# A change to a kernel

A Trainium2 kernel in raw Bass. Each change is traced through the code before it is run; then its result is given, and at the end why.

## The inputs

The reference program's inputs, by name, type and shape:

~~~text
L0_attn_x: float32 [8, 512, 256]
L0_attn_sf_w: float32 [256, 256]
L0_attn_sf_b: float32 [256]
L0_attn_mask: float32 [256, 256]
L0_attn_wq: float32 [256, 256]
L0_attn_bq: float32 [256]
L0_attn_wk: float32 [256, 256]
L0_attn_bk: float32 [256]
L0_attn_wv: float32 [256, 256]
L0_attn_bv: float32 [256]
L0_attn_wo: float32 [256, 256]
L0_attn_bo: float32 [256]
L0_attn_ff1_w: float32 [1024, 256]
L0_attn_ff1_b: float32 [1024]
L0_attn_ff2_w: float32 [256, 1024]
L0_attn_ff2_b: float32 [256]
L0_attn_g1: float32 [256]
L0_attn_b1: float32 [256]
L0_attn_g2: float32 [256]
L0_attn_b2: float32 [256]
L0_attn_g3: float32 [256]
L0_attn_b3: float32 [256]
L0_ffn_centroids: float32 [8, 256]
L0_ffn_ln_g: float32 [8, 256]
L0_ffn_ln_b: float32 [8, 256]
L0_ffn_w1: float32 [8, 1024, 256]
L0_ffn_b1: float32 [8, 1024]
L0_ffn_w2: float32 [8, 256, 1024]
L0_ffn_b2: float32 [8, 256]
~~~

## The kernel

This version passes the check below. Parts that the changes do not touch are left out, as marked.

~~~python
from contextlib import ExitStack
import concourse.bass as bass
from concourse import mybir
ALU = mybir.AluOpType
ACT = mybir.ActivationFunctionType
AX = mybir.AxisListType
F32 = mybir.dt.float32
BF16 = mybir.dt.bfloat16
I32 = mybir.dt.int32
U32 = mybir.dt.uint32
P = 128
NB, S, H = 8, 512, 256
NT = S // P
KD = H // P
NH, D = 16, 16
FF = 4 * H
FM = FF // P
NG = 4
GPAIRS = NH // 8
STEPS = 9
NE = 8
N_TOK = NB * S
QT = P // 4
NQ = P // QT
PART_ROWS = (slice(0, 2 * QT), slice(2 * QT, 3 * QT), slice(3 * QT, P))
NP = len(PART_ROWS)
PART_OF = (0, 0, 1, 2)
N_SLOT = (N_TOK + NE * (P - 1)) // P
XW = H + 4
EPS = 1e-5
UN, WN, XN, EN = 3, 4, 6, 4
N_CUT = 5
N_EARLY = -(-(N_CUT * S - NE * (P - 1)) // P)
N_FULL = -(-(N_TOK - NE * (P - 1)) // P)
N_MIX = -(-((N_TOK + NE * (QT - 1)) // QT - NQ * N_FULL) // NQ)
N_TILE = N_FULL + N_MIX
N_LATE = N_TILE - N_EARLY
MIXED = {N_EARLY + i: (i + 1) * N_MIX // N_LATE for i in range(N_LATE) if (i + 2) * N_MIX // N_LATE > (i + 1) * N_MIX // N_LATE}
FULL = {j: j - sum(i < j for i in MIXED) for j in range(N_TILE) if j not in MIXED}
assert list(MIXED.values()) == list(range(N_MIX)) and NE <= (NQ - 2) * N_MIX
N_TAB = (N_EARLY, N_FULL - N_EARLY, N_MIX, 2 * N_MIX)
UNIT = (P, P, 2 * QT, QT)
N_MOST = max(N_TAB)
assert N_MOST <= N_SLOT
C_G1, C_B1, C_G2, C_B2, C_G3, C_B3, C_BQ, C_BK, C_F1B, C_ME, C_MO = 0, 2, 4, 6, 8, 10, 12, 14, 16, 24, 25
NCOL = 26
C_DESC = 2 * P + S
NCON = C_DESC + 2 * NT * NE + NT
SLC_LE = NE * 32
SLC_J = SLC_LE + NE * NE + N_SLOT * NE
E_G, E_B, E_B1, E_B2 = 0, 2, 4, 12
EW = 12 + H
KT = P // 2
NKT = S // KT
PIECES = (((0, 0, 0),), ((0, 1, 64), (0, 7, 0)), ((0, 6, 0), (0, 2, 128)), ((0, 5, 0), (0, 3, 192)),
          ((0, 4, 0), (1, 4, 256)),
          ((1, 0, 0),), ((1, 1, 64), (1, 7, 0)), ((1, 6, 0), (1, 2, 128)), ((1, 5, 0), (1, 3, 192)))
MASKED = ((KT, 0), (2 * KT, 5 * KT), (3 * KT, 3 * KT), (4 * KT, 0), (KT, 0))
N_MASK, TRIANGLES = 7, (0, 3, 5, 6)
WEIGHED = ((0, (0,)), (1, (0, 1)), (2, (0, 1)), (3, (0, 1)), (4, (0,)), (4, (1,)), (5, (0,)), (6, (0, 1)), (7, (0, 1)),
           (8, (0, 1)))
AVS = len(WEIGHED)
FIRST, LAST = (0, 5), (4, 9)
VISITS = {3: (0, 1, 2), 5: (3, 4), 7: (5, 6, 7)}
VISITS0 = {2: (0,), 3: (1,), 4: (2,), 5: (3, 4), 7: (5, 6), 8: (7,)}
BUFFERS0, BUFFERS = (0, 1, 2, 3, 0, 1, 2, 3, 0), (0, 1, 2, 0, 1, 2, 0, 1, 0)
UNITS = ((0,), (1, 2), (3, 4), (5,), (6, 7), (8, 9), (10, 11), (12,), (13,))
UNITS1 = ((), (0, 1, 2)) + UNITS[2:]
N_ARENA = 16320
N_RING = KD * FF
LANE = 16
NORMS = ("ln1", "ln2", "ln3", "ln4")
class Count:
    def __init__(self):
        self.n = 0
    def up(self):
        self.n += 1
        return self.n
def build(nc, x, sfw, sfm, wq, wk, wv, wo, ff1, ff2, cent, rows, cols, consts, slotc, w1, w2, epack, out):
    xs_dram = nc.dram_tensor("token_store", (N_TOK + P, XW), F32, kind="Internal").ap()
    table = nc.dram_tensor("slot_table", ((NE + 1) * N_TOK * LANE, 1), I32, kind="Internal").ap()
    with ExitStack() as ctx:
        def sb(name, shape, dt=F32):
            return ctx.enter_context(nc.sbuf_tensor(name, shape, dt))
        def sem(name):
            return ctx.enter_context(nc.semaphore(name))
        ps = ctx.enter_context(nc.psum_tensor("ps", [P, 8, 512], F32))
        w2_sb = sb("w2_sb", [P, NE * FM * H])
        wts = sb("wts", [P, 4 * KD * H])
        arena = sb("arena", [P, N_ARENA])
        w1_ring = [wts[:, :]] + [arena[:, u * N_RING:(u + 1) * N_RING] for u in range(WN - 1)]
        con = sb("con", [P, NCON])
        nhalf = sb("nhalf", [P, NT])
        eps4 = sb("eps4", [P, NT])
        spare = sb("spare", [P, 4])
        s_w1 = [sem(f"s_w1{u}") for u in range(WN + 2)]
        s_w2, s_xstore, s_pad, s_tab = sem("s_w2"), sem("s_xstore"), sem("s_pad"), sem("s_tab")
        s_scat = [sem(f"s_scat{t}") for t in range(NT)]
        ident = con[:, 0:P]
        tri_u = con[:, P:2 * P]
        causal = con[:, 2 * P:2 * P + S]
        desc8 = con[:, C_DESC:C_DESC + NT * NE].rearrange("p (t e) -> p t e", t=NT)
        ebase = con[:, C_DESC + NT * NE:C_DESC + NT * NE + NE]
        tok0 = con[:, NCON - NT:NCON]
        sfT, wqT, wkT, wvT = (wts[:, i * KD * H:(i + 1) * KD * H].rearrange("p (k h) -> p k h", k=KD) for i in range(4))
        slc = con[0:1, P:P + 32 + NE * NE + N_SLOT]
        k128, jj = slc[:, 0:32], slc[:, 32 + NE * NE:]
        le = slc[:, 32:32 + NE * NE].rearrange("p (e f) -> p e f", e=NE)
        tmp = con[0:1, P + 256:P + 256 + NE * 32]
        wv_heads = wvT.rearrange("p k (h g d) -> p k h g d", g=2, d=D)
        woT = sb("woT", [P, KD, H])
        ff1T = sb("ff1T", [P, KD, FF])
        ff2T = sb("ff2T", [P, FM, H])
        centT = sb("centT", [P, KD, 32])
        affT = sb("affT", [P, NT, 32])
        col = sb("col", [P, NCOL])
        bkm = sb("bkm", [P, KD, 2])
        triu_b = sb("triu_b", [P, P], BF16)
        ones_b = sb("ones_b", [P, P], BF16)
        bvp = sb("bvp", [P, NH // 2, D])
        padid = sb("padid", [P, (NE + 1) * N_TOK // P], I32)
        parts, at = {}, 0
        for name, size in (("kT", KD * 2 * S), ("att", 2 * 4 * S), ("xin", NT * H), ("x1", NT * H), ("rowb", 4 * H),
                           ("qT", KD * S), ("mask", N_MASK * KT), ("vA", NT * NH * 32), ("nT", 2 * S), ("nD", S),
                           ("ctxT", KD * S), ("xkf", NT * H)):
            parts[name] = arena[:, at:at + size]
            at += size
        assert at == N_ARENA and KD * 2 * S + 2 * 4 * S == 3 * N_RING
        xin, xkf, x1 = (parts[n].rearrange("p (t h) -> p t h", h=H) for n in ("xin", "xkf", "x1"))
        mask = parts["mask"]
        rowb = parts["rowb"].rearrange("p (k h) -> p k h", k=4)
        qT = parts["qT"].rearrange("p (k s) -> p k s", k=KD)
        kT = parts["kT"].rearrange("p (k t g c) -> p k t g c", k=KD, t=NKT, g=2)
        vA = parts["vA"].rearrange("p (t h c) -> p t h c", t=NKT, h=NH // 2)
        att = parts["att"].rearrange("p (b f s) -> p b f s", b=2, f=4)
        nT = parts["nT"].rearrange("p (g q c) -> p g q c", g=2, c=32)
        nD = parts["nD"].rearrange("p (q c) -> p q c", c=32)
        ctxT = parts["ctxT"].rearrange("p (k s) -> p k s", k=KD)
        qT1 = w2_sb[:, (NE - 2) * FM * H:(NE - 2) * FM * H + KD * S].rearrange("p (k s) -> p k s", k=KD)
        kT1 = w2_sb[:, (NE - 1) * FM * H:].rearrange("p (k t g c) -> p k t g c", k=KD, t=NKT, g=2)
        avg = att[:, 0, 0, 0:P]
        b1b = att[:, 0, 1, 0:KD * P].rearrange("p (k q) -> p k q", k=KD)
        warm = att[:, 1, 0, :]
        x3x2 = sb("x3x2", [P, KD * S + NT * H])
        xT3 = x3x2[:, 0:KD * S].rearrange("p (k s) -> p k s", k=KD)
        x2 = x3x2[:, KD * S:].rearrange("p (t h) -> p t h", t=NT)
        den = sb("den", [P, 2, S // 32])
        rden = sb("rden", [P, 2, S // 32])
        r2xhT = sb("r2xhT", [P, 2 * NT * H + KD * S])
        r2 = r2xhT[:, 0:NT * H].rearrange("p (t h) -> p t h", t=NT)
        xhT = r2xhT[:, NT * H:]
        xh = xhT[:, 0:NT * H].rearrange("p (t h) -> p t h", t=NT)
        xT = xhT[:, NT * H:].rearrange("p (k s) -> p k s", k=KD)
        hT = sb("hT", [P, FM, S])
        w1_ring += [hT[:, u * FM // 2:(u + 1) * FM // 2, :].rearrange("p f s -> p (f s)") for u in range(2)]
        w2_copy = [ff1T[:, :, :].rearrange("p k f -> p (k f)"), ff2T[:, :, :].rearrange("p f h -> p (f h)"), x3x2[:, :],
                   r2xhT[:, 0:2 * NT * H]]
        hrow = xT[:, :, :].rearrange("p k s -> p (k s)")
        sfM = hT[:, 0, :].rearrange("p (k h) -> p k h", k=KD)
        sfG = hT[:, 1, :].rearrange("p (k h) -> p k h", k=KD)
        zrow = hT[:, 2, 0:XW]
        x4 = sb("x4", [P, NT, XW])
        x4T = xT
        xT0 = xT
        ohf = sb("ohf", [P, NT, NE])
        amax2 = sb("amax2", [P, NT])
        oh = sb("oh", [P, NT + 2, NE], BF16)
        base = sb("base", [P, NE])
        posf = sb("posf", [P, NT, NE])
        pos1 = sb("pos1", [P, NT])
        posi = sb("posi", [P, NT], U32)
        tokf = sb("tokf", [P, NT])
        toki = sb("toki", [P, NT], I32)
        cnt, full, til, end, beg, upto, ntaken, wh = (
            sb(n, [1, NE]) for n in ("cnt", "full", "til", "end", "beg", "upto", "ntaken", "wh"))
        extra, nhalves = sb("extra", [1, NE]), sb("nhalves", [1, NE])
        ind, onh = (sb(n, [1, N_MOST, NE]) for n in ("ind", "onh"))
        tabf = sb("tabf", [1, 3, N_MOST])
        over = sb("over", [1, N_MOST])
        tabs = [sb(f"tab{k}", [1, 3 * n], I32) for k, n in enumerate(N_TAB)]
# ... lines 181 to 185 left out
        def weights(b, n):
            u = (BUFFERS if b else BUFFERS0)[n]
            if u < 2:
                return att[:, u, :, :]
            return xhT[:, :].rearrange("p (f s) -> p f s", f=4) if b else hT[:, 4 * u - 8:4 * u - 4, :]
        def released(n):
            return 1 + max(w for w, (k, _) in enumerate(WEIGHED) if k == n)
        def wait_weights(eng, b, n):
            buffers = BUFFERS if b else BUFFERS0
            had = [k for k in range(n) if buffers[k] == buffers[n]]
            if had:
                eng.wait_ge(s_av, AVS * b + released(had[-1]))
            elif b:
                eng.wait_ge(s_av, AVS * b)
            if n == 2 and b == 0:
                eng.wait_ge(s_pad, 16)
            if n == 2 and b:
                eng.wait_ge(s_T["ln3"], 2 * b)
                eng.wait_ge(s_v, 2 * b + 2)
                eng.wait_ge(s_k, 2 * b + 2)
                if b > 1:
                    eng.wait_ge(s_af, b - 1)
        s_load_s, s_load, s_load_a, s_load_f = sem("s_load_s"), sem("s_load"), sem("s_load_a"), sem("s_load_f")
        s_load_c, s_load_i, s_load_r = sem("s_load_c"), sem("s_load_i"), sem("s_load_r")
        s_slc = sem("s_slc")
        s_x = sem("s_x")
        s_warm, s_fill, s_const, s_sfg, s_sfc, s_copied, s_pa0, s_mask = (
            sem(f"s_{n}") for n in ("warm", "fill", "const", "sfg", "sfc", "copied", "pa0", "mask"))
        s_pa, s_pb, s_xb2, s_r2 = sem("s_pa"), sem("s_pb"), sem("s_xb2"), sem("s_r2")
        s_var = {w: sem(f"s_var_{w}") for w in NORMS}
        s_eps = {w: sem(f"s_eps_{w}") for w in NORMS}
        s_rs = {w: sem(f"s_rs_{w}") for w in NORMS}
        s_nm0, s_nm = sem("s_nm0"), sem("s_nm")
        s_xh = {w: sem(f"s_xh_{w}") for w in NORMS}
        s_T = {w: sem(f"s_T_{w}") for w in NORMS}
        s_Te = {w: sem(f"s_Te_{w}") for w in NORMS}
        s_Td = {w: sem(f"s_Td_{w}") for w in NORMS}
        s_xT, s_xTe, s_sf, s_x1 = sem("s_xT"), sem("s_xTe"), sem("s_sf"), sem("s_x1")
        s_q, s_k, s_v = sem("s_q"), sem("s_k"), sem("s_v")
        s_qe, s_ke, s_ve = sem("s_qe"), sem("s_ke"), sem("s_ve")
        s_s, s_sd, s_sa, s_av = sem("s_s"), sem("s_sd"), sem("s_sa"), sem("s_av")
        s_nT = sem("s_nT")
        s_cT, s_wo, s_x2 = sem("s_cT"), sem("s_wo"), sem("s_x2")
        s_f1, s_f1e = sem("s_f1"), sem("s_f1e")
        s_f2, s_r3 = sem("s_f2"), sem("s_r3")
        s_af, s_oh, s_rk, s_pos = sem("s_af"), sem("s_oh"), sem("s_rk"), sem("s_pos")
        h_T, h_Te = sem("h_T"), sem("h_Te")
        s_dve = sem("s_dve")
        def row(k):
            return rowb[:, k, :].unsqueeze(1).broadcast_to([P, NT, H])
        def halves(bank):
            return ps[:, bank, :].rearrange("p (t h) -> p t h", t=2)
        def quarter(bank, t):
            return ps[:, bank + t // 2, (t % 2) * H:(t % 2) * H + H]
        ids = sb("ids", [P, N_TILE], I32)
        R = range(UN)
        def ring(at, size, count):
            return [arena[:, at + u * size:at + (u + 1) * size] for u in range(count)]
        at = 3 * N_RING
        ep = ring(at, EW + 12 * (NP - 1), EN)
        at += EN * (EW + 12 * (NP - 1))
        xg = ring(at, XW, 4)
        at += 4 * XW
        sxh = ring(at, H, 2)
        at += 2 * H
        sxT = ring(at, KD * P, 1)
        assert at + KD * P <= 3 * N_RING + 2 * NT * H + 4 * H
        at = 3 * N_RING + 2 * NT * H + 4 * H
        sxT += ring(at, KD * P, 2)
        sxh += ring(at + 2 * KD * P, H, 1)
        at += 2 * KD * P + H
        xx = ring(at, H, UN)
        at += UN * H
        xg += ring(at, XW, 2)
        at += 2 * XW
        hTs = ring(at, FM * P, UN)
        at += UN * FM * P
        rr = ring(at, H, UN)
        at += UN * H
        oo = ring(at, H, UN)
        assert at + UN * H <= N_ARENA
        sxT = [v.rearrange("p (k s) -> p k s", k=KD) for v in sxT]
        shT = [v.rearrange("p (f s) -> p f s", f=FM) for v in hTs]
        ex = [sb(f"ex{u}", [P, 1]) for u in R]
        al = [sb(f"al{u}", [P, 1]) for u in R]
        sst = [[sb(f"est{k}{u}", [P, 6]) for u in R] for k in range(2)]
        smv = [[sb(f"emv{k}{u}", [P, 2]) for u in R] for k in range(2)]
        srs = [[sb(f"ers{k}{u}", [P, 1]) for u in R] for k in range(2)]
        d_ids = [sem(f"d_ids{u}") for u in range(XN)]
        d_ep = [sem(f"d_ep{u}") for u in range(EN)]
        d_xg = [sem(f"d_xg{u}") for u in range(XN)]
        d_out = [sem(f"d_out{u}") for u in R]
        m_ha, m_hb, m_Ta, m_Tb, m_add, m_add2, m_w2 = (sem(f"m_{n}") for n in ("ha", "hb", "Ta", "Tb", "add", "add2", "w2"))
        w1_of, before, turn_w1, queue, used = {}, {}, {}, list(range(WN)), {}
        for j in range(N_TILE):
            if j == 2 * WN:
                queue = [WN, WN + 1] + queue
            w1_of[j] = [queue.pop(0) for _ in range(NP if j in MIXED else 1)]
            queue += w1_of[j]
            before[j] = [used[u][-1] if u in used else -1 for u in w1_of[j]]
            for u in w1_of[j]:
                used.setdefault(u, []).append(j)
            turn_w1[j] = [16 * len(used[u]) for u in w1_of[j]]
        p_ex, p_xx, p_e1, p_al = (sem(f"p_{n}") for n in ("ex", "xx", "e1", "al"))
        p_var, p_eps, p_rs, p_st = ([sem(f"p_{n}{k}") for k in range(2)] for n in ("var", "eps", "rs", "st"))
        p_xh, p_xT, p_xTe, p_l1a, p_l1d = (sem(f"p_{n}") for n in ("xh", "xT", "xTe", "l1a", "l1d"))
        p_hTa, p_hTd, p_l2, p_y, p_pre, p_o = (sem(f"p_{n}") for n in ("hTa", "hTd", "l2", "y", "pre", "o"))
        def turn(j, ring=UN):
            return 16 * (j // ring + 1)
        def turn_of(j, ring, parts):
            return 16 * sum(parts if i in MIXED else 1 for i in range(j % ring, j + 1, ring))
        def quarter_rows(q):
            return slice(q * QT, (q + 1) * QT)
        def columns_of(part):
            return EW + 12 * (part - 1) if part else 0
        def pe_keep_warm(eng, bank, count):
            for _ in range(count):
                eng.matmul(ps[:, bank, :].rearrange("p (c q) -> p c q", c=4), ident,
                           ident.unsqueeze(1).broadcast_to([P, 4, P]), start=True, stop=True)
        def pe_transposes(eng, src, banks, done):
            for kd in range(KD):
                for t in range(NT):
                    last = eng.transpose(ps[:, banks[kd], t * P:(t + 1) * P], src[:, t, kd * P:(kd + 1) * P], ident)
                last.then_inc(done, 1)
# ... lines 310 to 324 left out
        def pe_x_T(eng, b, kd, bank):
            eng.wait_ge(s_x, 16 * (b + 1))
            if b:
                eng.wait_ge(s_r3, 2 * (b - 2) + 1)
            if b and kd:
                eng.wait_ge(s_xTe, 2 * b + 1)
            for t in range(NT):
                last = eng.transpose(ps[:, bank, t * P:(t + 1) * P], xin[:, t, kd * P:(kd + 1) * P], ident)
            last.then_inc(s_xT, 1)
# ... lines 334 to 343 left out
        def pe_ln2_T(eng, b, bank=0):
            for i in range(2):
                eng.wait_ge(s_xh["ln2"], 2 * b + i + 1)
                for kd in range(KD):
                    for t in (2 * i, 2 * i + 1):
                        last = eng.transpose(ps[:, bank + kd, t * P:(t + 1) * P], xh[:, t, kd * P:(kd + 1) * P], ident)
                    if i:
                        last.then_inc(s_T["ln2"], 1)
# ... lines 352 to 369 left out
        def pe_ahead_x_T(eng):
            eng.wait_ge(s_x, 2 * 16)
            for kd in range(KD):
                for t in range(NT):
                    last = eng.transpose(ps[:, 6 + kd, t * P:(t + 1) * P], xin[:, t, kd * P:(kd + 1) * P], ident)
                last.then_inc(s_xT, 1)
        def pe_ahead_head(eng, w, m, bank, done):
            for kd in range(KD):
                last = eng.matmul(ps[:, bank, :], w[:, kd, m * P:(m + 1) * P], xT[:, kd, :], start=kd == 0, stop=kd == KD - 1)
            last.then_inc(done, 1)
# ... lines 380 to 451 left out
        def pe_proj_o(eng, b):
            eng.wait_ge(s_cT, 2 * b + 2)
            for t in range(NT):
                for kd in range(KD):
                    last = eng.matmul(quarter(4, t), ctxT[:, kd, t * P:(t + 1) * P], woT[:, kd, :], start=kd == 0,
                                      stop=kd == KD - 1)
                if t % 2:
                    last.then_inc(s_wo, 1)
        def pe_ln3_T(eng, b):
            eng.wait_ge(s_xh["ln3"], b + 1)
            if b:
                eng.wait_ge(s_r3, 2 * b)
            else:
                eng.wait_ge(s_qe, 4)
            pe_transposes(eng, xh, (6, 7), s_T["ln3"])
# ... lines 467 to 476 left out
        def pe_ffn2_part(eng, b, t, part):
            for m in part:
                last = eng.matmul(quarter(6, t), hT[:, m, t * P:(t + 1) * P], ff2T[:, m, :], start=m == 0,
                                  stop=m == FM - 1)
            if t % 2 and FM - 1 in part:
                last.then_inc(s_f2, 1)
        def pe_ffn2(eng, b, t, half):
            if t == 0 and half == 0:
                eng.wait_ge(s_f1e, FM * b + FM)
            pe_ffn2_part(eng, b, t, range(4 * half, 4 * half + 4))
        def pe_unit(eng, f, k):
            if k < FM:
                pe_ffn1(eng, f, k)
            else:
                pe_ffn2(eng, f, (k - FM) // 2, k % 2)
        def pe_ln4_T(eng, g):
            eng.wait_ge(s_xh["ln4"], g + 1)
            pe_transposes(eng, x4, (4, 5), s_T["ln4"])
        def pe_affinity_tiles(eng, bank):
            for kd in range(KD):
                for s in range(4):
                    last = eng.matmul(ps[32 * s:32 * s + 32, bank, 0:P].rearrange("p (t i) -> p t i", t=NT), centT[:, kd, :],
                                      x4T[:, kd, :].rearrange("p (t q i) -> p t q i", t=NT, q=4)[:, :, s, :],
                                      start=kd == 0, stop=kd == KD - 1, skip_group_check=True)
            return last
        def pe_affinity(eng, g):
            eng.wait_ge(s_Te["ln4"], g + 1)
            eng.wait_ge(s_Td["ln4"], g + 1)
            pe_affinity_tiles(eng, 5).then_inc(s_af, 1)
# ... lines 506 to 516 left out
        def pe_late_affinity(eng):
            eng.wait_ge(h_Te, 2)
            pe_affinity_tiles(eng, 7).then_inc(s_af, 1)
        def pe_rank(eng, g, bank=5):
            eng.wait_ge(s_oh, g + 1)
            def sums(t):
                return ps[:, bank, P + t * NE:P + (NT + 1) * NE]
            def chosen(t):
                return oh[:, t:t + NT + 1, :].rearrange("p t e -> p (t e)")
# ... lines 526 to 530 left out
        def slot_pe_x_T(eng, j):
            u = j % UN
            eng.wait_ge(p_xh, j + 1)
            if j:
                eng.wait_ge(p_xTe, j)
            for kd in range(KD):
                last = eng.transpose(ps[:, 6, kd * P:(kd + 1) * P], sxh[u][:, kd * P:(kd + 1) * P], ident)
            last.then_inc(p_xT, 1)
# ... lines 539 to 569 left out
        def slot_pe_between(eng, then):
            if then < N_TILE:
                slot_pe_x_T(eng, then)
            if then - 1 in MIXED:
                mixed_pe_turn(eng, then - 1)
        def mixed_pe_layer1(eng, j):
            u, b0 = j % UN, 2 * (j % 2)
            for p in range(NP):
                eng.wait_ge(s_w1[w1_of[j][p]], turn_w1[j][p])
            eng.wait_ge(p_xTe, j + 1)
# ... lines 580 to 588 left out
        def mixed_pe_turn(eng, j):
            b0, i = 2 * (j % 2), MIXED[j]
            for k, (ready, done) in enumerate(((m_ha, m_Ta), (m_hb, m_Tb))):
                eng.wait_ge(ready, i + 1)
                for f in range(4):
                    last = eng.transpose(ps[:, b0 + k, f * P:(f + 1) * P], hrow[:, (4 * k + f) * P:(4 * k + f + 1) * P], ident)
                last.then_inc(done, 1)
        def mixed_pe_layer2(eng, j, then):
# ... lines 597 to 599 left out
            eng.wait_ge(p_y, j - 1)
            eng.wait_ge(m_w2, NP * (MIXED[j] + 1))
            for f in range(FM):
                if f == 4:
                    slot_pe_between(eng, then)
                for q in range(NQ):
                    w = w2_copy[(NP * MIXED[j] + PART_OF[q]) % len(w2_copy)]
                    last = eng.matmul(ps[quarter_rows(q), 4 + j % 2, 0:H], shT[u][:, f, quarter_rows(q)],
                                      w[:, f * H:(f + 1) * H], start=f == 0, stop=f == FM - 1, skip_group_check=True)
            last.then_inc(p_l2, 1)
        def slot_pe_weights(eng, j):
            if j == N_EARLY:
                eng.wait_ge(s_tab, 2)
            return slot_entry(eng, j, 0, (NE - 1) * FM * H)
# ... lines 614 to 720 left out
        def dve_row_stats(eng, w, src, half):
            for t in (2 * half, 2 * half + 1):
                last = eng.bn_stats(stats[w][:, t, :], src[:, t, 0:H])
            return last
        def dve_mean_var(eng, w, last):
            last.then_inc(s_dve, 1)
            eng.wait_ge(s_dve, dve.up())
            for t in range(NT):
                last = eng.bn_aggr(mv[w][:, t, :], stats[w][:, t, :])
            last.then_inc(s_var[w], 1)
        def dve_normalise(eng, b, w, src, dst):
            eng.wait_ge(s_rs[w], b + 1)
            for t in range(NT):
                last = eng.tensor_scalar(dst[:, t, 0:H], src[:, t, 0:H], mv[w][:, t, 0:1], rstd[w][:, t:t + 1],
                                         ALU.subtract, ALU.mult)
            last.then_inc(s_xh[w], 1)
        def dve_ln1_stats(eng, b):
            eng.wait_ge(s_x, 16 * (b + 1))
            dve_row_stats(eng, "ln1", xin, 0)
            dve_mean_var(eng, "ln1", dve_row_stats(eng, "ln1", xin, 1))
        def dve_first_constants(eng):
            eng.wait_ge(s_fill, 1)
            eng.wait_ge(s_load_c, 16)
            eng.tensor_copy(triu_b[:, :], tri_u)
            eng.tensor_copy(tokf[:, :], tok0).then_inc(s_pos, 1)
            for kd in range(KD):
                eng.tensor_tensor(bkm[:, kd, :], col[:, C_ME:C_ME + 2], col[:, C_BK + kd:C_BK + kd + 1].broadcast_to([P, 2]),
                                  ALU.mult)
            eng.tensor_copy(base[:, :], ebase).then_inc(s_copied, 1)
# ... lines 750 to 784 left out
        def dve_ln2(eng, b):
            if b >= 2:
                eng.wait_ge(s_T["ln3"], 2 * b - 2)
            for i in range(2):
                eng.wait_ge(s_rs["ln2"], 2 * b + i + 1)
                for t in (2 * i, 2 * i + 1):
                    last = eng.tensor_scalar(xh[:, t, :], x1[:, t, :], mv["ln2"][:, t, 0:1], rstd["ln2"][:, t:t + 1],
                                             ALU.subtract, ALU.mult)
                last.then_inc(s_xh["ln2"], 1)
        def dve_ln2_T(eng, b, bank=0):
            eng.wait_ge(s_T["ln2"], 2 * b + 2)
            eng.wait_ge(s_sf, 2 * b + 2)
            eng.tensor_scalar(xT[:, 1, :], ps[:, bank + 1, :], col[:, C_G2 + 1:C_G2 + 2], col[:, C_B2 + 1:C_B2 + 2], ALU.mult,
                              ALU.add).then_inc(s_Td["ln2"], 1)
# ... lines 799 to 809 left out
        def masked(b, n):
            return 3 * (n + 1) if b == 0 else 3 * STEPS + STEPS * (b - 1) + n + 1
        def score_views(b, n, banks):
            w = MASKED[n % 5][0]
            dst, src = weights(b, n)[:, banks, :], ps[:, banks, :]
            if n == 4:
                o, i = (v.rearrange("p s (c q) -> p (s c) q", c=2) for v in (dst, src))
                return (o[:, :, 0:w], i[:, :, 0:w]), (o[:, :, w:], i[:, :, w:])
            return (dst[:, :, 0:w], src[:, :, 0:w]), (dst[:, :, w:], src[:, :, w:])
        def dve_mask(eng, b, n, banks):
            o, i = score_views(b, n, banks)[0]
            w, at = MASKED[n % 5]
            eng.scalar_tensor_tensor(out=o, in0=i, scalar=0.0, in1=mask[:, at:at + w].unsqueeze(1).broadcast_to([P, i.shape[1], w]),
                                     op0=ALU.max, op1=ALU.mult).then_inc(s_sd, 1)
        def dve_first_scores(eng, n):
            if n == 0:
                eng.wait_ge(s_mask, 1)
            eng.wait_ge(s_s, n + 1)
            wait_weights(eng, 0, n)
            dve_mask(eng, 0, n, slice(0, 2))
            dve_mask(eng, 0, n, slice(2, 4))
            o, i = score_views(0, n, slice(3, 4))[1]
            eng.tensor_scalar(o, i, 0.0, None, ALU.max).then_inc(s_sd, 1)
        def act_first_scores(eng, n):
            wait_weights(eng, 0, n)
            for k, banks in enumerate((slice(0, 2), slice(2, 3))):
                eng.wait_ge(s_sd, 3 * n + k + 1)
                o, i = score_views(0, n, banks)[1]
                last = eng.activation(o, i, ACT.Relu)
            last.then_inc(s_sa, 1)
        def dve_scores(eng, b, n):
            eng.wait_ge(s_s, STEPS * b + n + 1)
            wait_weights(eng, b, n)
            dve_mask(eng, b, n, slice(0, 4))
        def dve_turn_out(eng, b, grp):
            eng.wait_ge(s_av, AVS * b + LAST[grp // 2] + 1)
            eng.transpose(nT[:, grp % 2, :, :].rearrange("p q c -> p (q c)"), ps[:, 4 + grp % 2, :]).then_inc(s_nT, 1)
# ... lines 847 to 860 left out
        def dve_add_o(eng, b):
            eng.wait_ge(s_xb2, b + 1)
            for i in range(2):
                eng.wait_ge(s_wo, 2 * b + i + 1)
                v = x2[:, 2 * i:2 * i + 2, :]
                eng.tensor_tensor(v, halves(4 + i), v, ALU.add).then_inc(s_x2, 1)
                eng.wait_ge(s_x2, 2 * b + i + 1)
                last = dve_row_stats(eng, "ln3", x2, i)
            return last
        def dve_ln3(eng, b):
            if b < NB - 1:
                eng.wait_ge(s_T["ln2"], 2 * b + 4)
            dve_normalise(eng, b, "ln3", x2, xh)
        def dve_ln3_T(eng, b):
            eng.wait_ge(s_T["ln3"], 2 * b + 2)
            if b:
                eng.wait_ge(s_f1, FM * b)
            eng.tensor_scalar(xT3[:, 1, :], ps[:, 7, :], col[:, C_G3 + 1:C_G3 + 2], col[:, C_B3 + 1:C_B3 + 2], ALU.mult,
                              ALU.add).then_inc(s_Td["ln3"], 1)
        def dve_add_ffn(eng, b, i):
            eng.wait_ge(s_f2, 2 * b + i + 1)
            eng.wait_ge(s_r2, b + 1)
            v = r2[:, 2 * i:2 * i + 2, :]
            eng.tensor_tensor(v, halves(6 + i), v, ALU.add).then_inc(s_r3, 1)
            eng.wait_ge(s_r3, 2 * b + i + 1)
            return dve_row_stats(eng, "ln4", r2, i)
        def dve_ln4_T(eng, g):
            eng.wait_ge(s_T["ln4"], 2 * g + 2)
            eng.tensor_copy(x4T[:, 1, :], ps[:, 5, :]).then_inc(s_Td["ln4"], 1)
# ... lines 890 to 1002 left out
            def expert(v):
                return v[:, :].unsqueeze(1).broadcast_to([1, n, NE])
# ... lines 1005 to 1033 left out
        def slot_dve_stats(eng, j, k, src):
            u = j % UN
            eng.bn_stats(sst[k][u][:, :], src).then_inc(p_st[k], 1)
            eng.wait_ge(p_st[k], j + 1)
            eng.bn_aggr(smv[k][u][:, :], sst[k][u][:, :]).then_inc(p_var[k], 1)
        def slot_dve_in_stats(eng, j):
            eng.wait_ge(d_xg[j % XN], turn(j, XN))
            slot_dve_stats(eng, j, 0, xg[j % XN][:, 0:H])
        def slot_dve_in_norm(eng, j):
            u = j % UN
            eng.wait_ge(p_rs[0], j + 1)
            if j == 2:
                eng.wait_ge(s_s, STEPS * NB)
            if j >= UN:
                eng.wait_ge(p_xT, j - UN + 1)
            eng.tensor_scalar(sxh[u], xg[j % XN][:, 0:H], smv[0][u][:, 0:1], srs[0][u][:, :], ALU.subtract,
                              ALU.mult).then_inc(p_xh, 1)
        def slot_dve_alpha(eng, j):
            u = j % UN
            eng.wait_ge(p_ex, j + 1)
            eng.tensor_scalar(al[u][:, :], ex[u][:, :], 1.0, None, ALU.add).then_inc(p_e1, 1)
            eng.wait_ge(p_e1, j + 1)
            eng.reciprocal(al[u][:, :], al[u][:, :]).then_inc(p_al, 1)
        def slot_dve_hidden(eng, j):
            u = j % UN
            eng.wait_ge(p_l1d, j + 1)
            eng.wait_ge(d_ep[j % EN], turn_of(j, EN, 2 * NP))
            if j < UN:
                eng.wait_ge(s_av, AVS * NB)
# ... lines 1063 to 1065 left out
            for f in range(4, FM):
                last = eng.tensor_scalar(shT[u][:, f, :], ps[:, 2 * (j % 2) + 1, (f - 4) * P:(f - 3) * P],
                                         ep[j % EN][:, E_B1 + f:E_B1 + f + 1], 0.0, ALU.add, ALU.max)
            last.then_inc(p_hTd, 1)
        def slot_dve_bias(eng, j):
            u = j % UN
            if j == 0:
                eng.wait_ge(s_wo, 2 * NB)
                eng.wait_ge(s_r2, NB)
            eng.wait_ge(d_ep[j % EN], turn_of(j, EN, 2 * NP))
            eng.wait_ge(p_xx, j + 1)
            eng.wait_ge(p_al, j + 1)
            eng.scalar_tensor_tensor(out=rr[u], in0=ep[j % EN][:, E_B2:E_B2 + H], scalar=al[u][:, :], in1=xx[u], op0=ALU.mult,
                                     op1=ALU.add).then_inc(p_pre, 1)
        def slot_dve_out_stats(eng, j):
            u = j % UN
            eng.wait_ge(p_l2, j + 1)
            eng.wait_ge(p_pre, j + 1)
            eng.scalar_tensor_tensor(out=rr[u], in0=ps[:, 4 + j % 2, 0:H], scalar=al[u][:, :], in1=rr[u], op0=ALU.mult,
                                     op1=ALU.add).then_inc(p_y, 1)
            eng.wait_ge(p_y, j + 1)
            slot_dve_stats(eng, j, 1, rr[u])
        def slot_dve_out_norm(eng, j):
            u = j % UN
            eng.wait_ge(p_rs[1], j + 1)
            if j >= UN:
                eng.wait_ge(d_out[u], turn(j - UN))
            eng.tensor_scalar(oo[u], rr[u], smv[1][u][:, 0:1], srs[1][u][:, :], ALU.subtract, ALU.mult).then_inc(p_o, 1)
        def mixed_dve_rows(eng, j):
            i = MIXED[j]
            eng.wait_ge(p_l1d, j + 1)
            if i:
                eng.wait_ge(m_Tb, i)
            else:
                eng.wait_ge(s_af, NB)
            eng.tensor_copy(hrow[:, S:2 * S], ps[:, 2 * (j % 2) + 1, :]).then_inc(m_hb, 1)
        def mixed_dve_hidden(eng, j):
            u, i, c = j % UN, MIXED[j], ep[j % EN]
            eng.wait_ge(d_ep[j % EN], turn_of(j, EN, 2 * NP))
            eng.wait_ge(p_l2, j - UN + 1)
            quarters = c[:, EW:EW + 12 * (NP - 1)].rearrange("p (q e) -> p e q", q=NP - 1)
            for k, (turned, done) in enumerate(((m_Ta, m_add), (m_Tb, m_add2))):
                eng.wait_ge(turned, i + 1)
# ... lines 1109 to 1113 left out
                eng.tensor_tensor(shT[u][:, f, 2 * QT:P].rearrange("p f (q c) -> p f q c", c=QT),
                                  src[:, :, 2 * QT:P].rearrange("p f (q c) -> p f q c", c=QT),
                                  quarters[:, e, :].unsqueeze(3).broadcast_to([P, 4, NP - 1, QT]), ALU.add).then_inc(done, 1)
            eng.wait_ge(m_add2, i + 1)
            eng.tensor_scalar(shT[u][:, 4:FM, :], shT[u][:, 4:FM, :], 0.0, None, ALU.max).then_inc(p_hTd, 1)
# ... lines 1119 to 1252 left out
        def act_ln2_T(eng, b, bank=0):
            eng.wait_ge(s_T["ln2"], 2 * b + 1)
            eng.wait_ge(s_sf, 2 * b + 2)
            eng.activation(xT[:, 0, :], ps[:, bank, :], ACT.Identity, bias=col[:, C_B2:C_B2 + 1],
                           scale=col[:, C_G2:C_G2 + 1]).then_inc(s_Te["ln2"], 1)
# ... lines 1258 to 1266 left out
        def act_keys(eng, b, heads=range(KD), banks=(4, 5)):
            for m in heads:
                eng.wait_ge(s_k, 2 * b + m + 1)
                for par, c in ((0, C_ME), (1, C_MO)):
                    last = eng.activation((kT1 if b == 1 else kT)[:, m, :, par, :],
                                          ps[:, banks[m], :].rearrange("p (t c) -> p t c", c=KT), ACT.Identity,
                                          bias=bkm[:, m, par:par + 1], scale=col[:, c:c + 1])
                last.then_inc(s_ke, 1)
        def act_ln3_T(eng, b):
            eng.wait_ge(s_T["ln3"], 2 * b + 1)
            if b:
                eng.wait_ge(s_f1, FM * b)
            eng.activation(xT3[:, 0, :], ps[:, 6, :], ACT.Identity, bias=col[:, C_B3:C_B3 + 1],
                           scale=col[:, C_G3:C_G3 + 1]).then_inc(s_Te["ln3"], 1)
        def act_ffn1(eng, b, m):
            eng.wait_ge(s_f1, FM * b + m + 1)
            if m == 0:
                eng.wait_ge(s_f2, 2 * b) if b else eng.wait_ge(s_av, AVS)
            eng.activation(hT[:, m, :], ps[:, 6 + m % 2, :], ACT.Relu,
                           bias=col[:, C_F1B + m:C_F1B + m + 1]).then_inc(s_f1e, 1)
        def act_scores(eng, b, n):
            eng.wait_ge(s_sd, masked(b, n))
            wait_weights(eng, b, n)
            o, i = score_views(b, n, slice(0, 4))[1]
            eng.activation(o, i, ACT.Relu).then_inc(s_sa, 1)
# ... lines 1292 to 1300 left out
        def act_values_bias(eng):
            eng.wait_ge(s_load_r, 16)
            pairs = rowb[:, 3, :].rearrange("p (h g d) -> p h g d", g=2, d=D)
            for g in range(2):
                r = slice(g * KT, (g + 1) * KT)
                last = eng.activation(bvp[r, :, :], pairs[r, :, g, :], ACT.Copy)
            last.then_inc(s_mask, 1)
# ... lines 1308 to 1316 left out
        def act_ln4_T(eng, g):
            eng.wait_ge(s_T["ln4"], 2 * g + 1)
            eng.activation(x4T[:, 0, :], ps[:, 4, :], ACT.Copy).then_inc(s_Te["ln4"], 1)
        def act_late_T(eng, h):
            eng.wait_ge(h_T, h + 1)
            if h == 0:
                eng.wait_ge(s_af, NB - 1)
            eng.activation(x4T[:, :, 2 * h * P:(2 * h + 2) * P], ps[:, 7, :].rearrange("p (k s) -> p k s", k=KD),
                           ACT.Copy).then_inc(h_Te, 1)
        def slot_act_norm(eng, j):
            u = j % UN
            eng.wait_ge(d_xg[j % XN], turn(j, XN))
            if j == 0:
                eng.wait_ge(s_av, AVS * NB)
            if j >= UN:
                eng.wait_ge(p_al, j - UN + 1)
            eng.activation(ex[u][:, :], xg[j % XN][:, H:H + 1], ACT.Exp, scale=-1.0).then_inc(p_ex, 1)
            if j >= UN:
                eng.wait_ge(p_pre, j - UN + 1)
            eng.activation(xx[u], xg[j % XN][:, 0:H], ACT.Copy, scale=2.0).then_inc(p_xx, 1)
        def slot_act_x_T(eng, j):
            u, c = j % UN, ep[j % EN]
            eng.wait_ge(p_xT, j + 1)
            eng.wait_ge(d_ep[j % EN], turn_of(j, EN, 2 * NP))
            if j < UN:
                eng.wait_ge(s_xb2, NB)
# ... lines 1343 to 1352 left out
        def slot_act_hidden(eng, j):
            u = j % UN
            eng.wait_ge(p_l1a, j + 1)
            if j < UN:
                eng.wait_ge(s_av, AVS * NB)
                eng.wait_ge(s_wo, 2 * NB)
            else:
                eng.wait_ge(p_l2, j - UN + 1)
            for f in range(4):
                last = eng.activation(shT[u][:, f, :], ps[:, 2 * (j % 2), f * P:(f + 1) * P], ACT.Relu,
                                      bias=ep[j % EN][:, E_B1 + f:E_B1 + f + 1])
            last.then_inc(p_hTa, 1)
        def mixed_act_rows(eng, j):
            i = MIXED[j]
            eng.wait_ge(p_l1a, j + 1)
            if i:
                eng.wait_ge(m_Ta, i)
            else:
                eng.wait_ge(s_af, NB)
            eng.activation(hrow[:, 0:S], ps[:, 2 * (j % 2), :], ACT.Copy).then_inc(m_ha, 1)
        def mixed_act_hidden(eng, j):
            u = j % UN
            eng.wait_ge(m_add, MIXED[j] + 1)
            eng.activation(shT[u][:, 0:4, :], shT[u][:, 0:4, :], ACT.Relu).then_inc(p_hTa, 1)
        def mixed_act_weights(eng, n):
            slots = list(MIXED)
            i, p = n // NP, n % NP
            if n == 0:
                eng.wait_ge(s_tab, len(N_TAB))
# ... lines 1382 to 1387 left out
            else:
                eng.wait_ge(p_l2, slots[(n - len(w2_copy)) // NP] + 1)
            at = part_entry(eng, slots[i], p, 0, (NE - 1) * FM * H)
            eng.activation(w2_copy[n % len(w2_copy)], w2_sb[:, bass.ds(at, FM * H)], ACT.Copy).then_inc(m_w2, 1)
# ... lines 1392 to 1430 left out
        def act_program(eng):
# ... lines 1432 to 1457 left out
            for j in range(2, N_TILE):
# ... lines 1459 to 1464 left out
                if j in MIXED:
                    mixed_act_weights(eng, NP * MIXED[j] + 1)
                elif j == N_EARLY or j - 1 in MIXED and MIXED[j - 1] + 1 < N_MIX:
                    mixed_act_weights(eng, NP * (MIXED[j - 1] + 1) if j - 1 in MIXED else 0)
                if j + 1 < N_TILE:
                    slot_act_x_T(eng, j + 1)
# ... lines 1471 to 1474 left out
                if j in MIXED:
                    mixed_act_weights(eng, NP * MIXED[j] + 2)
                if j == 2:
                    act_ln4(eng, f)
                if j == 3:
                    act_late_T(eng, 1)
        def pool_rstd(eng, b, w):
            eng.wait_ge(s_var[w], b + 1)
            eng.tensor_tensor(rstd[w][:, :], mv[w][:, :, 1], eps4[:, 0:NT], ALU.add).then_inc(s_eps[w], 1)
            eng.wait_ge(s_eps[w], b + 1)
            eng.tensor_tensor(rstd[w][:, :], rstd[w][:, :], nhalf[:, 0:NT], ALU.pow).then_inc(s_rs[w], 1)
        def pool_rstd_ln2(eng, b):
            for i in range(2):
                v = rstd["ln2"][:, 2 * i:2 * i + 2]
                eng.wait_ge(s_var["ln2"], 2 * b + i + 1)
                eng.tensor_tensor(v, mv["ln2"][:, 2 * i:2 * i + 2, 1], eps4[:, 0:2], ALU.add).then_inc(s_eps["ln2"], 1)
                eng.wait_ge(s_eps["ln2"], 2 * b + i + 1)
                eng.tensor_tensor(v, v, nhalf[:, 0:2], ALU.pow).then_inc(s_rs["ln2"], 1)
        def pool_shift4(eng, g):
            eng.wait_ge(s_rs["ln4"], g + 1)
            eng.tensor_tensor(nmean[:, :], mv["ln4"][:, :, 0], rstd["ln4"][:, :], ALU.mult).then_inc(s_nm0, 1)
            eng.wait_ge(s_nm0, g + 1)
            eng.tensor_tensor(nmean[:, :], nmean[:, :], neg1[:, :], ALU.mult).then_inc(s_nm, 1)
        def pool_pre_a(eng, b):
            eng.wait_ge(s_x, 16 * (b + 1))
            eng.wait_ge(s_xh["ln2"], 2 * b)
            eng.tensor_tensor(x1[:, :, :], xin[:, :, :], row(0), ALU.add).then_inc(s_pa, 1)
        def pool_pre_b(eng, b):
            if b:
                eng.wait_ge(s_r2, b)
            else:
                eng.wait_ge(s_load_r, 16)
            eng.tensor_tensor(xkf[:, :, :], xin[:, :, :], row(2), ALU.add).then_inc(s_pb, 1)
        def pool_pre2(eng, b):
            eng.wait_ge(s_x1, 2 * b + 2)
            if b:
                eng.wait_ge(s_xh["ln3"], b)
                eng.wait_ge(s_r2, b)
            eng.tensor_tensor(x2[:, :, :], x1[:, :, :], row(1), ALU.add).then_inc(s_xb2, 1)
        def pool_scatter_ids(eng, g):
            for t in range(NT):
                eng.wait_ge(s_scat[t], 16 * (g + 1))
            eng.wait_ge(s_pos, g + 2)
            eng.tensor_tensor(spare[:, 3:4], spare[:, 2:3], spare[:, 2:3], ALU.add)
            for t in range(NT):
                eng.indirect_dma_start(out=table, out_offset=bass.IndirectOffsetOnAxis(ap=posi[:, t:t + 1], axis=0),
                                       in_=toki[:, t:t + 1], in_offset=None).then_inc(s_scat[t], 16)
        def pool_residual2(eng, b):
            eng.wait_ge(s_x2, 2 * b + 2)
            if b:
                eng.wait_ge(s_xh["ln4"], b)
            else:
                eng.wait_ge(s_xh["ln3"], 1)
            eng.tensor_tensor(r2[:, :, :], xkf[:, :, :], x2[:, :, :], ALU.add).then_inc(s_r2, 1)
        def slot_pool_gather(eng, j):
            u = j % XN
            eng.wait_ge(d_ids[u], turn_of(j, XN, NP))
            if j == 0:
                eng.wait_ge(s_pad, 16)
# ... lines 1534 to 1540 left out
            if j == N_EARLY:
                eng.wait_ge(s_xstore, 16 * NB)
            if j >= XN:
                eng.wait_ge(p_xh, j - XN + 1)
                eng.wait_ge(p_xx, j - XN + 1)
            rows_of = xs_dram[0:N_CUT * S, :] if j < N_EARLY else xs_dram
            eng.indirect_dma_start(out=xg[u], out_offset=None, in_=rows_of,
                                   in_offset=bass.IndirectOffsetOnAxis(ap=ids[:, j:j + 1], axis=0)).then_inc(d_xg[u], 16)
        def slot_pool_rstd(eng, j, k):
            u = j % UN
            eng.wait_ge(p_var[k], j + 1)
            eng.tensor_tensor(srs[k][u][:, :], smv[k][u][:, 1:2], eps4[:, 0:1], ALU.add).then_inc(p_eps[k], 1)
            eng.wait_ge(p_eps[k], j + 1)
            eng.tensor_tensor(srs[k][u][:, :], srs[k][u][:, :], nhalf[:, 0:1], ALU.pow).then_inc(p_rs[k], 1)
        def slot_pool_scatter(eng, j):
            u = j % UN
            eng.wait_ge(p_o, j + 1)
            eng.indirect_dma_start(out=out, out_offset=bass.IndirectOffsetOnAxis(ap=ids[:, j:j + 1], axis=0),
                                   in_=oo[u], in_offset=None, bounds_check=N_TOK - 1,
                                   oob_is_err=False).then_inc(d_out[u], 16)
        def pool_empty_lists(eng):
            c, w = (NE + 1) * N_TOK // P, LANE // NT
            for t in range(NT):
                eng.dma_start(table.rearrange("(p c) o -> p (c o)", p=P)[:, t * w * c:(t + 1) * w * c].rearrange(
                    "p (w c) -> p w c", w=w), padid[:, :].unsqueeze(1).broadcast_to([P, w, c])).then_inc(s_scat[t], 16)
# ... lines 1566 to 1630 left out
        def sp_load_x(eng, b):
            if b:
                eng.wait_ge(s_pa, b - 1) if b > 1 else eng.wait_ge(s_pa0, 1)
                eng.wait_ge(s_pb, b)
                eng.wait_ge(s_var["ln1"], b)
                eng.wait_ge(s_xT, 2 * b)
            eng.dma_start(xin[:, :, :], x[b * S:(b + 1) * S, :].rearrange("(t p) h -> p t h", p=P)).then_inc(s_x, 16)
        def sp_store_x(eng, g):
            eng.wait_ge(s_oh, g + 1)
            eng.dma_start(xs_dram[g * S:(g + 1) * S, :].rearrange("(t p) c -> p t c", p=P),
                          x4[:, :, :]).then_inc(s_xstore, 16)
        def slot_entry(eng, j, field, most):
            k, i = (0, j) if j < N_EARLY else (1, FULL[j] - N_EARLY)
            return eng.value_load(tabs[k][0:1, field * N_TAB[k] + i:field * N_TAB[k] + i + 1], min_val=0, max_val=most)
        def part_entry(eng, j, p, field, most):
            k, i = (3, 2 * MIXED[j] + p - 1) if p else (2, MIXED[j])
            i += field * N_TAB[k]
            return eng.value_load(tabs[k][0:1, i:i + 1], min_val=0, max_val=most)
        def slot_sp_ids(eng, j):
            if j >= XN:
                eng.wait_ge(d_xg[j % XN], turn(j - XN, XN))
            places = table.rearrange("(r l) o -> r (l o)", l=LANE)
            if j not in MIXED:
                at = slot_entry(eng, j, 1, NE * N_TOK)
                eng.dma_start(ids[:, j:j + 1], places[bass.ds(at, P), 0:1],
                              allow_slow_non_contiguous=True).then_inc(d_ids[j % XN], 16)
                return
            if MIXED[j] == 0:
                eng.wait_ge(s_tab, len(N_TAB))
            for p, rows in enumerate(PART_ROWS):
                at = part_entry(eng, j, p, 1, NE * N_TOK)
                eng.dma_start(ids[rows, j:j + 1], places[bass.ds(at, rows.stop - rows.start), 0:1],
                              allow_slow_non_contiguous=True).then_inc(d_ids[j % XN], 16)
        def slot_sp_rows(eng, j):
            if j in MIXED:
                return [part_entry(eng, j, p, 2, (NE - 1) * P) for p in range(NP)]
            return [slot_entry(eng, j, 2, (NE - 1) * P)]
        def slot_sp_ep(eng, j, at):
            if j >= EN:
                eng.wait_ge(p_y, j - EN + 1)
                eng.wait_ge(p_hTa, j - EN + 1)
                eng.wait_ge(p_hTd, j - EN + 1)
            if j not in MIXED:
                eng.dma_start(ep[j % EN][:, 0:EW], epack[bass.ds(at[0], P), :]).then_inc(d_ep[j % EN], 16)
                return
            for p, rows in enumerate(PART_ROWS):
                c = columns_of(p)
                eng.dma_start(ep[j % EN][:, c:c + 12], epack[bass.ds(at[p], P), 0:12],
                              allow_slow_non_contiguous=True).then_inc(d_ep[j % EN], 16)
                eng.dma_start(ep[j % EN][rows, E_B2:E_B2 + H],
                              epack[bass.ds(at[p], rows.stop - rows.start), E_B2:E_B2 + H]).then_inc(d_ep[j % EN], 16)
        def slot_sp_w1(eng, j, at):
            if j == 0:
                eng.wait_ge(s_v, 2 * NB)
            elif j == 1:
                eng.wait_ge(s_s, STEPS * NB)
            elif j < WN:
                eng.wait_ge(s_av, AVS * NB)
            for p, u in enumerate(w1_of[j]):
                if before[j][p] >= 0:
                    eng.wait_ge(p_l1d, before[j][p] + 1)
                elif u >= WN:
                    eng.wait_ge(s_f2, 2 * NB)
                eng.dma_start(w1_ring[u], w1[bass.ds(at[p], P), :]).then_inc(s_w1[u], 16)
        def sp_program(eng):
            sp_load_x(eng, 0)
            eng.dma_start(ident, consts[:, 0:P]).then_inc(s_load_i, 16)
            eng.dma_start(rowb[:, 0, :], rows[:, 0, :]).then_inc(s_load, 16)
            eng.dma_start(con[:, P:NCON], consts[:, P:NCON]).then_inc(s_load_c, 16)
            eng.dma_start(rowb[:, 1:4, :], rows[:, 1:4, :]).then_inc(s_load_r, 16)
            for d, src in ((wqT[:, :, :], wq), (wkT[:, :, :], wk), (wvT[:, :, :], wv), (woT[:, :, :], wo)):
                eng.dma_start(d, src).then_inc(s_load_a, 16)
            for d, src in ((ff1T[:, :, :], ff1), (ff2T[:, :, :], ff2), (centT[:, :, 0:NE], cent)):
                eng.dma_start(d, src).then_inc(s_load_f, 16)
            eng.wait_ge(s_fill, 1)
            eng.dma_start(xs_dram[N_TOK:N_TOK + P, :], zrow).then_inc(s_pad, 16)
            eng.wait_ge(s_copied, 1)
            eng.wait_ge(s_mask, 1)
            for d, src in ((k128, slotc[:, 0:32]), (slc[:, 32:32 + NE * NE], slotc[:, SLC_LE:SLC_LE + NE * NE]),
                           (jj, slotc[:, SLC_J:SLC_J + N_SLOT])):
                eng.dma_start(d, src).then_inc(s_slc, 16)
            for b in range(NB):
                if b < NB - 1:
                    if b >= 2:
                        sp_store_x(eng, b - 2)
                    sp_load_x(eng, b + 1)
                    eng.wait_ge(s_x, 16 * (b + 2))
                if b == NE - 2:
                    eng.wait_ge(s_s, 2 * STEPS)
                eng.dma_start(w2_sb[:, b * FM * H:(b + 1) * FM * H], w2[b * P:(b + 1) * P, :]).then_inc(s_w2, 16)
                if b == NB - 1:
                    for t in range(NT):
                        eng.wait_ge(s_scat[t], 16 * (N_CUT + 1))
                    eng.wait_ge(s_tab, 1)
                    for j in range(XN):
                        slot_sp_ids(eng, j)
                    slot_sp_w1(eng, 0, slot_sp_rows(eng, 0))
                    eng.wait_ge(s_pb, NB)
                    eng.wait_ge(s_xb2, NB)
                    eng.wait_ge(s_xT, 2 * NB)
                    for j in range(EN):
                        slot_sp_ep(eng, j, slot_sp_rows(eng, j))
            sp_store_x(eng, NB - 3)
            slot_sp_ids(eng, XN)
            for j in range(1, WN):
                slot_sp_w1(eng, j, slot_sp_rows(eng, j))
            sp_store_x(eng, NB - 2)
            for j in range(WN, N_TILE):
                if j == 8:
                    sp_store_x(eng, NB - 1)
                if j + 3 == N_EARLY:
                    for t in range(NT):
                        eng.wait_ge(s_scat[t], 16 * (NB + 1))
                    eng.wait_ge(s_tab, 2)
                at = slot_sp_rows(eng, j)
                slot_sp_ep(eng, j, at)
                slot_sp_w1(eng, j, at)
                if XN <= j + 3 < N_TILE:
                    slot_sp_ids(eng, j + 3)
        with nc.Block() as block:
            block.sync(sp_program)
            block.gpsimd(pool_program)
            block.scalar(act_program)
            block.tensor(pe_program)
            block.vector(dve_program)
def kernel(**inputs):
    import numpy as np
    import concourse.bacc as bacc
    from concourse.bass_utils import run_bass_kernel_spmd
    a = {k: np.asarray(v) for k, v in inputs.items()}
    def by_rows(w):
        return np.ascontiguousarray(w.T.reshape(-1, P, w.shape[0]).transpose(1, 0, 2))
    def column(v):
        return v.reshape(-1, P).T
    f32 = np.float32
    c = "L0_attn_"
    half = (np.arange(P) // D % 2)[:, None]
    scale = f32(D ** -0.5)
    cols = np.concatenate([column(a[c + n]) for n in ("g1", "b1", "g2", "b2", "g3", "b3", "bq", "bk", "ff1_b")]
                          + [(half == 0) * scale, (half == 1) * scale], axis=1).astype(f32)
    rows = np.stack([np.broadcast_to(a[c + n], (P, H)) for n in ("sf_b", "bo", "ff2_b", "bv")], axis=1)
    i = np.arange(P)
    e = np.arange(NE)
    consts = np.concatenate([
        np.eye(P), i[:, None] < i[None, :], i[:, None] <= np.arange(S)[None, :],
        np.broadcast_to(np.tile(NE - e, NT), (P, NT * NE)), np.broadcast_to(np.tile(e * N_TOK, NT), (P, NT * NE)),
        i[:, None] + P * np.arange(NT)[None, :]], axis=1).astype(f32)
    slotc = np.concatenate([np.tile(P * np.arange(32), NE), np.tril(np.ones((NE, NE))).ravel(),
                            np.repeat(np.arange(N_SLOT), NE), np.arange(N_SLOT)])[None, :].astype(f32)
    f = "L0_ffn_"
    w1 = np.concatenate([by_rows(w).reshape(P, -1) for w in a[f + "w1"]], axis=0)
    w2 = np.concatenate([by_rows(w).reshape(P, -1) for w in a[f + "w2"]], axis=0)
    epack = np.concatenate([np.concatenate([column(a[f + "ln_g"][k]), column(a[f + "ln_b"][k]),
                                            column(a[f + "b1"][k]), np.broadcast_to(a[f + "b2"][k], (P, H))], axis=1)
                            for k in range(NE)], axis=0)
    arrays = dict(x=a[c + "x"].reshape(N_TOK, H), sfw=by_rows(a[c + "sf_w"]), sfm=by_rows(a[c + "mask"]),
                  wq=by_rows(a[c + "wq"]), wk=by_rows(a[c + "wk"]), wv=by_rows(a[c + "wv"]), wo=by_rows(a[c + "wo"]),
                  ff1=by_rows(a[c + "ff1_w"]), ff2=by_rows(a[c + "ff2_w"]), cent=by_rows(a[f + "centroids"]),
                  rows=rows, cols=cols, consts=consts, slotc=slotc, w1=w1, w2=w2, epack=epack)
    nc = bacc.Bacc("TRN2", target_bir_lowering=False, num_devices=1)
    args, feed = [], {}
    for name, v in arrays.items():
        v = np.ascontiguousarray(v)
        feed[f"in_{name}"] = v
        args.append(nc.dram_tensor(f"in_{name}", v.shape, mybir.dt.from_np(v.dtype), kind="ExternalInput").ap())
    out = nc.dram_tensor("out_y", (N_TOK, H), F32, kind="ExternalOutput").ap()
# ... lines 1797 to 1800 left out
~~~

## The check

Each version is built for the chip and then run in the instruction-level simulator with its race detector on. The run must end, and the outputs must be finite and agree with the reference within bounds. A version can fail by a data race, a semaphore race, a deadlock, NaN or inf, wrong values, a read of memory that it has not written, or a refusal by the build. The simulator fills memory that was never written with NaN and refuses most reads of bytes that still belong to an earlier tile. The race detector takes semaphore waits and drains, with what follows from them, as order. Queue order serves between TensorE's matmuls and transposes, except in the row-tile case below; on another engine it does not order a compute instruction's write after an earlier compute instruction's read, whatever the distance. It also counts as data races, when nothing orders them, two engines on one PSUM bank and 32-partition quadrant, reads included; two matmuls from different row tiles of one tiling mode into one bank and quadrant; and two Pool instructions in which different Q7 cores both read or both write the same 16 partitions, the cores being counted from each operand's start partition. A wait on an engine's compute instruction covers its earlier compute instructions. Most reads of SBUF or PSUM bytes last written under another tensor's name are refused, padding included.

## Change 1, to the kernel above

~~~diff
--- before.py
+++ after.py
@@ -28,7 +28,7 @@
 N_SLOT = (N_TOK + NE * (P - 1)) // P
 XW = H + 4
 EPS = 1e-5
-UN, WN, XN, EN = 3, 4, 6, 4
+UN, WN, XN, EN = 3, 4, 6, 6
 N_CUT = 5
 N_EARLY = -(-(N_CUT * S - NE * (P - 1)) // P)
 N_FULL = -(-(N_TOK - NE * (P - 1)) // P)
@@ -118,6 +118,7 @@
         triu_b = sb("triu_b", [P, P], BF16)
         ones_b = sb("ones_b", [P, P], BF16)
         bvp = sb("bvp", [P, NH // 2, D])
+        ep_more = sb("ep_more", [P, 2, EW + 12 * (NP - 1)])
         padid = sb("padid", [P, (NE + 1) * N_TOK // P], I32)
         parts, at = {}, 0
         for name, size in (("kT", KD * 2 * S), ("att", 2 * 4 * S), ("xin", NT * H), ("x1", NT * H), ("rowb", 4 * H),
@@ -242,8 +243,8 @@
         def ring(at, size, count):
             return [arena[:, at + u * size:at + (u + 1) * size] for u in range(count)]
         at = 3 * N_RING
-        ep = ring(at, EW + 12 * (NP - 1), EN)
-        at += EN * (EW + 12 * (NP - 1))
+        ep = ring(at, EW + 12 * (NP - 1), EN - 2) + [ep_more[:, u, :] for u in range(2)]
+        at += (EN - 2) * (EW + 12 * (NP - 1))
         xg = ring(at, XW, 4)
         at += 4 * XW
         sxh = ring(at, H, 2)
~~~

### Trace

1. The hunks in order.
 - Constant: `EN` goes from 4 to 6. It touches `ep[j % EN]`, `d_ep[j % EN]`, `turn_of(j, EN, 2 * NP)`, the reuse waits `j - EN + 1` and the SP loop `for j in range(EN)`.
 - New SBUF tensor `ep_more`, [128, 2, 292] fp32, 2336 bytes per partition.
 - `ep` is now four arena slices plus two slices of `ep_more`; `at` advances by `(EN - 2)` = 4 entries.

2. Does the arena shift? EW = 12 + 256 = 268, and an entry is 268 + 24 = 292 floats. Before, `at` grew by 4 × 292 = 1168; now by (6 − 2) × 292 = 1168. `xg`, `sxh` and `sxT` keep their places, and the two asserts see the same totals.

3. Space, in bytes per partition:
 - `w2_sb` 65536, `arena` 65280, `wts` 8192, `con` 3344, `woT` 2048, `ff1T` 8192 and `ff2T` 8192 make 160784.
 - `x3x2` 8192, `r2xhT` 12288, `hT` 16384, `x4` 4160 and `padid` 1152 bring it to 202960.
 - The small constants and views (`nhalf`, `eps4`, `spare`, `centT`, `affT`, `col`, `bkm`, `triu_b`, `ones_b`, `bvp`, `den`, `rden`) add 2216, giving 205176. The routing tensors from `ohf` to `toki` add 464, giving 205640.
 - With N_TAB = (13, 12, 9, 18), the [1, NE] rows add 320, `ind`/`onh` 1152, `tabf`/`over`/`tabs`/`ids` 1048, and the per-slot statistics 240, giving 208400.
 - `stats`, `mv`, `rstd`, `nmean` and `neg1` are allocated in lines not printed. From their use they are roughly 620, giving about 209020.
 - Adding 2336 gives about 211356, plus near 900 if each tensor rounds to 32 bytes: about 212270. The Trainium skill's SBUF page gives about 208 KiB usable, 212992 bytes. It appears to fit narrowly; the hidden lines leave a small doubt.

4. Semaphores: `d_ep` has six instead of four. The printed names come to about 145, below the 256 on the core, of which some are reserved. Operands: `ep_more[:, u, :]` is a [128, 292] view like the arena slices, fp32 in SBUF. Its first use is a DMA write. Columns 268 to 291 are written only in mixed tiles, and `mixed_dve_hidden` reads them only there. No fault here.

5. Which tiles are mixed? `MIXED` adds 13 + i when (i+2)·9//21 > (i+1)·9//21. At i = 0 both are 0; at i = 1 it is 1 > 0, so tile 14 is the first. Tiles 4 and 5 are plain: one DMA, +16 each. `turn_of(4, 6, 6)` = 16 and `turn_of(10, 6, 6)` = 32.

6. Who loads each entry? At b = 7 SP runs `for j in range(EN): slot_sp_ep(eng, j, slot_sp_rows(eng, j))`, now j = 0 to 5. Afterwards `for j in range(WN, N_TILE):` starts at WN = 4 and calls `slot_sp_ep(eng, j, at)` again. With EN = WN = 4 the two ranges met exactly. Now j = 4 and j = 5 are loaded twice.

7. Does something order the two loads of tile 4? In `slot_sp_ep`, `if j >= EN` is false for 4, so no wait precedes the second DMA. Between the two, SP waits on `s_oh`, `d_xg[0]`, `s_v`/`s_s`/`s_av` counts and, for reused w1 buffers, `p_l1d`. None is `d_ep[4]`. One route through another engine would be a consumer of tile 4 that had waited on `d_ep[4]` before something SP waits for. For j = 4, the second `slot_sp_ep` comes before `slot_sp_w1(4)`; waits printed up to there concern the batches and the gather of tile 0. The Trainium skill's DMA page says two DMAs on one queue are not ordered; only the completion semaphore orders them. Both write `ep[4][:, 0:EW]`, with equal bytes.

8. The consumers: `slot_act_x_T(4)`, `slot_dve_hidden(4)` and `slot_dve_bias(4)` wait for `d_ep[4]` ≥ 16, which the first load alone can meet. The second load may still be writing while `slot_act_x_T(4)` reads. Nothing orders that write before or after the reads of `slot_act_x_T(4)`.

9. Later turns: after both loads `d_ep[4]` stands at 32. Tile 10 waits for 32, already met before its own load completes, so the reads of `slot_act_x_T(10)` race that DMA too and may use tile 4's expert parameters. The same holds for `d_ep[5]` and tile 11. Tile 6 waits `p_y` ≥ 1, `p_hTa` ≥ 1 and `p_hTd` ≥ 1 and reuses slot 0, loaded once; slots 0 to 3 are consistent.

10. Ranking: the double load of `ep[4]` is met first, on every schedule, as two unordered DMA writes to the same bytes of `ep_more`. Stale parameters for tiles 10 and 11 come later. The space doubt is small. Forecast: a data race on `ep_more`.

Verdict before the run: it fails with a data race (chance of passing: 3 in 100).

### Result

The version failed with a data race.

~~~text
RaceCondition: Single-core race (core 0)
READ(ep_more) without proper synchronization with prior op WRITE(ep_more) that updates d_ep4 to 32, but this READ only waited on d_ep4 >= 16. The prior op is SDMA packets on HWDGE queue of SP (qSPDynamicHW) engines 0,1,2,3,4,5,6,7,8,9,10,11,12,13,14,15 (#55 on engine 0).
Prior Instruction I-400 :  SP DMACopy out=[dt.float32@ep_more_set:[[584, 128], [1, 268]], R64[SP_bcreg0_lo:SP_bcreg0_hi]] in=[dt.float32@in_epack_set:R[SP_tmp_398][[268, 128], [1, 268]], R64[SP_bcreg0_lo:SP_bcreg0_hi]] queue=qSPDynamicHW mode=Copy oob_is_err=True cce_op=AluOpType.bypass single_packet=False ant_dge_precooked=True  update:S[d_ep4]+=16
Current Instruction I-4049 : ACT Activation wait:S[p_l1d]>=2 out=[dt.float32@arena_set+9216:[[16320, 128], [1, 128]]] in=[dt.float32@ps_set+3072:[[4096, 128], [1, 128]], dt.float32@ep_more_set+2:[[584, 128], [1, 1]], dt.float32@ep_more_set:[[584, 128], [1, 1]], 0] func=ActivationFunctionType.Identity 
~~~

## Trying a fix

Steps 6 to 8 found this fault. I-400, whose update takes `d_ep4` to 32, is tile 4's second load; I-4049 reads `ep_more` after waiting only for 16. The main SP loop must skip the entries that `range(EN)` already loaded; tile 5 needs the same.

~~~diff
--- before.py
+++ after.py
@@ -1745,5 +1745,6 @@
                     eng.wait_ge(s_tab, 2)
                 at = slot_sp_rows(eng, j)
-                slot_sp_ep(eng, j, at)
+                if j >= EN:
+                    slot_sp_ep(eng, j, at)
                 slot_sp_w1(eng, j, at)
                 if XN <= j + 3 < N_TILE:
~~~

Each tile now loads its parameters once, so `d_ep[4]` stands at 16 for tile 4 and reaches 32 only with tile 10, whose load waits for tile 4's last readers. All six turns agree with `turn_of`. The w1 and ids loads keep their coverage and their own waits. The build reached simulation, which settles the space doubt. The remaining risk is an order in left-out lines that rested on SP's former wait for tile j - 4. Chance of passing: 89 in 100.

The patched version passed the check.

The run confirms that the race on `ep_more` is gone and shows no second fault; the patched version was not run on a chip. The guard cures the fault: tiles 4 and 5 are loaded once, in the b = 7 block, and no wait is added. All six entries stay, so nothing of the change is given up. Ending the first loop at `range(WN)` would be another place to mend. The forecast's remaining risk in left-out lines did not show in this run.

## Why change 1 failed

The rule comes from the message and the Trainium skill's DMA page: a DMA's full completion count shows that its data landed, and a wait whose count an earlier load can meet does not show that this load has landed. Before the change `EN` = `WN` = 4, so the two loops met exactly. A chip would be exposed too (not run): tile 4's duplicate rewrites equal bytes, but tile 10 could read tile 4's parameters.

The trace in hindsight. The forecast was right, by the real cause: step 6 decided it, and steps 8 and 9 drew the consequences.

Step 7 is false in its list of waits "Between the two". The `s_v` wait is in `slot_sp_w1(0)`, issued before tile 4's first load, and `p_l1d` is first waited on in `slot_sp_w1(4)`, after tile 4's second load. The verdict, a data race, stands.

Step 10 has the fault met "as two unordered DMA writes"; the message names a read against the second write, the pair of step 8.

Step 3 left a space doubt over unprinted tensors; the patched version keeps the same tensors and passes, so the build had room. Step 9's count fault on tiles 10 and 11 is absent from the patched version, where the loads of those tiles are themselves what brings `d_ep[4]` and `d_ep[5]` to 32.

To carry over. When a ring depth is changed, check every loop split that relied on it equalling another constant: here the loads of `range(EN)` and of `range(WN, N_TILE)` have to cover each tile exactly once, by a matching bound or a guard. Where the ranges overlap, a tile is loaded twice and its slot's semaphore counts run ahead; where they leave a gap, a tile is not loaded at all.
